# A change to a kernel

A Trainium2 kernel in raw Bass. Each change is traced through the code before it is run; then its result is given, and at the end why.

## The inputs

From the reference program:

~~~python
kernel_name = 'mk_flamingo_gated_d1_seqx_r4_0c01fd'
~~~

The reference program's inputs, by name, type and shape:

~~~text
x: float32 [16, 128, 256]
ctx_1024: float32 [16, 128, 256]
g_xattn: float32 [1]
g_ffn: float32 [1]
L0_xattn_igate_w: float32 [8, 768]
L0_xattn_igate_b: float32 [8]
L0_xattn_fgate_w: float32 [8, 768]
L0_xattn_fgate_b: float32 [8]
L0_xattn_norm_w: float32 [256]
L0_ffn_rw1: float32 [256, 1024]
L0_ffn_rb1: float32 [1024]
L0_ffn_rw2: float32 [1024, 8]
L0_ffn_rb2: float32 [8]
L0_ffn_ew1: float32 [8, 256, 1024]
L0_ffn_eb1: float32 [8, 1024]
L0_ffn_ew2: float32 [8, 1024, 256]
L0_ffn_eb2: float32 [8, 256]
~~~

## The kernel

This version passes the check below. Parts that the changes do not touch are left out, as marked.

~~~python
from contextlib import ExitStack
import numpy as np
import concourse.bass as bass
from concourse import mybir
ALU = mybir.AluOpType
ACT = mybir.ActivationFunctionType
AXX = mybir.AxisListType.X
F32 = mybir.dt.float32
F32R = mybir.dt.float32r
BF16 = mybir.dt.bfloat16
I32 = mybir.dt.int32
U32 = mybir.dt.uint32
P = 128
NB, S, C = 16, 128, 256
NH, DH = 8, 32
N = NB * S
H = 1024
NE, TOPK, CAP = 8, 2, 1024
KC = C // P
KH = H // P
PAIRS = NB // 2
TILES = (N * TOPK + NE * (P - 1)) // P
SLOTS = NE * CAP
EMPTY_ROW = SLOTS
UB = 3
WS = 3
AHEAD = 4
NX = NE + 1
EP = 6
EARLY = EP * 2 * P * TOPK // NE // P
assert TILES % UB == 0 and NB % 4 == 0 and PAIRS == NE
assert EARLY == UB and (N * TOPK - EARLY * P + NE * (P - 1)) // P <= TILES - EARLY
EPS_LN, EPS_DEN = 1e-5, 1e-6
SCALE = float(DH) ** -0.5
FAR = 1.0e30
DEN_MAX = 1.0e18
GW = 32
NG = P // GW
class Count:
    def __init__(self, sem):
        self.sem, self.n = sem, 0
    def inc(self, ins):
        ins.then_inc(self.sem, 1)
        self.n += 1
    def wait(self, eng):
        if self.n:
            eng.wait_ge(self.sem, self.n)
    def restart(self, eng):
        self.wait(eng)
        eng.sem_clear(self.sem)
        self.n = 0
T_ORDER = ((0, 2), (0, 3), (1, 2), (1, 3), (0, 0), (0, 1), (2, 2), (2, 3), (3, 2), (3, 3), (1, 0), (1, 1),
           (2, 0), (2, 1), (3, 0), (3, 1))
def copied(g, c):
    return T_ORDER.index((g, c)) + 1
def has(p):
    return 0 <= p < PAIRS
def reached(eng, sem, value):
    if isinstance(value, int) and value <= 0:
        return
    eng.wait_ge(sem, value)
LAG = 4
BODIES = PAIRS + LAG
GB = 4
def build(nc, x, ctx_in, g_x, g_f, wg, gb, norm_w, rw1, rb1t, rw2, rb2, ew1, eb1t, ew2, eb2,
          cst, tri_in, tokids, meta_init, out):
    def dram(name, shape, dt):
        return nc.dram_tensor(name, shape, dt, kind="Internal").ap()
# ... lines 69 to 71 left out
    with ExitStack() as stack:
        def sb(name, shape, dt=F32):
            return stack.enter_context(nc.sbuf_tensor(name, shape, dt))
        def sem(name):
            return stack.enter_context(nc.semaphore(name))
        ps = stack.enter_context(nc.psum_tensor("ps", [P, 8, 512], F32))
# ... lines 78 to 100 left out
        rb2_sb = sb("rb2_sb", [P, 1])
        b1 = sb("b1", [P, NX, KH])
        pairs = sb("pairs", [P, PAIRS, 8, C])
        arena_at = (nc.sbuf_base + 31) // 32 * 32
        sb("arena", [P, 4 * WS * KC * H])
        def part_at(name, shape, at, dt=F32):
            return nc.alloc_sbuf_tensor_at(name, shape, dt, offset=arena_at + at)
        W_BYTES = 4 * WS * KC * H
        LAST = 4 * (WS - 1) * KC * H
# ... lines 110 to 160 left out
        before = sb("before", [P, 2, NE], BF16)
# ... lines 162 to 186 left out
        sched_row, sched_code, sched_pos = (sched[:, q, :] for q in range(3))
        meta_g = sb("meta_g", [P, UB, 2], I32)
        meta_s = sb("meta_s", [P, UB, 2], I32)
        w_raw = pairs[:, 0:4, :, :].rearrange("p (s l) m c -> p s l (m c)", s=2)
        work = pairs[:, 4:8, :, :].rearrange("p a m c -> p (a m c)")
        b2 = work[:, 0:NX * C].rearrange("p (e c) -> p e c", e=NX)
        xg, y = (work[:, q:q + UB * C].rearrange("p (u c) -> p u c", u=UB) for q in (NX * C, NX * C + UB * C))
        h_sb = work[:, 4096:5120]
# ... lines 195 to 203 left out
        LGT = ps[:, 7, 0:2 * P]
        LG = ps[:, 7, 256:256 + 2 * NE].rearrange("p (b e) -> p b e", b=2)
        PFX = ps[:, 7, 384:384 + 2 * NE].rearrange("p (b e) -> p b e", b=2)
        CNT = ps[:, 7, 448:448 + NE]
        PLAN = ps[0:1, 7, 0:3 * P].rearrange("p (q t) -> p q t", q=3)
        T4 = ps[:, 5:7, 256:512].rearrange("p k (b t) -> p k b t", b=2)
        def VC(p):
            return ps[:, 6 if p in (5, 7) else 7, :].rearrange("p (b n) -> p b n", b=2)
        M0 = (ps[:, 5:7, :], ps[:, bass.ds(4, 2, 3), :])
        GTS = ps[:, 6, 0:NB * 16].rearrange("p (b n) -> p b n", b=NB)
        FC = ps[:, 2, 2 * P:3 * P]
        AT = ps[:, 3, 2 * P:3 * P]
        MT = ps[:, 5, 0:P]
        def RH(m):
            return ps[:, 5 + m % 2, 0:2 * P]
        def row_of(p, m):
            return pairs[:, bass.ds(p, 1), m, :].rearrange("p a c -> p (a c)")
        def qk_of(p, u, c):
            return pairs[:, p, 4 + 2 * u + c // 2, (c % 2) * P:(c % 2 + 1) * P]
        def v_of(b):
            return v_part[b // 6][:, b % 6, :, :]
        def qk_chunk(g, c):
            return (pairs[:, 2 * g:2 * g + 2, 4:8, :]
                    .rearrange("p a (u k) (d t) -> p a u k d t", u=2, d=2)[:, :, :, c // 2, c % 2, :])
        HP = ps[:, 0:2, :]
        HT = ps[:, 2:4, :].rearrange("p b (m t) -> p (b m) t", m=4)
        YP = ps[:, 4, 0:C]
        XT = ps[:, 5, 0:KC * P].rearrange("p (c t) -> p c t", c=KC)
# ... lines 232 to 237 left out
        round1_in = [sem(f"round1_in{part}") for part in range(2)]
        b2_in = sem("b2_in")
        rw1h_ready = sem("rw1h_ready")
        rw1l_ready = sem("rw1l_ready")
        w1h_ready = sem("w1h_ready")
        w1l_ready = sem("w1l_ready")
        w2h_ready = sem("w2h_ready")
        w2l_ready = sem("w2l_ready")
# ... lines 246 to 330 left out
        N_CST, N_NORM, N_LATE, SETUP = 2, 3, 6, 9
        block = stack.enter_context(nc.Block())
        def consts(eng):
            eng.wait_ge(cst_in, 16 * N_CST)
        def late_consts(eng):
            eng.wait_ge(late_in, 16 * N_LATE)
        def tile_code(eng, i):
            return eng.value_load(sched_code[0:1, bass.ds(i, 1)], min_val=0, max_val=3 * NX - 1)
        def place_of(code):
            return code % NX % WS
        def load_weights(eng, pos, expert, place, parts=(0, 1)):
            for part in parts:
                first = isinstance(pos, int) and pos < 2
                if not first:
                    eng.wait_ge(raw_in[part], 16 * pos)
                src, n = ((ew1, KC), (ew2, KH))[part]
                rows = w_raw[:, bass.ds(place, 1), part, :].rearrange("p a n -> p (a n)")
                rows = rows.rearrange("p (k n) -> p k n", k=n)
                w = src[bass.ds(expert, 1), :, :].rearrange("a (k p) n -> p (a k) n", p=P)
                if isinstance(pos, int) and pos == 0:
                    for q in range(2):
                        ks = slice(q * n // 2, (q + 1) * n // 2)
                        eng.dma_start(rows[:, ks, :], w[:, ks, :]).then_inc(raw_in[part], 16)
                else:
                    eng.dma_start(rows, w).then_inc(round1_in[part] if first else raw_in[part], 16)
        def raw_weights(place, part):
            return w_raw[:, bass.ds(place, 1), part, :].rearrange("p a n -> p (a n)")
        def split_weights(w, place):
            return w[:, bass.ds(place, 1), :, :].rearrange("p a k n -> p (a k n)")
        def pool_waits(pool, step, *conditions):
            step.wait(pool)
            for sm_, v in conditions:
                reached(pool, sm_, v)
            step.inc(pool.tensor_tensor(spare[:], half[:, 0:1], half[:, 0:1], ALU.add))
            pool.wait_ge(setup_pool, SETUP)
            for sm_, v in conditions:
                reached(pool, sm_, v)
        @block.sync
        def _(sp):
            def load_group(g):
                for p in (2 * g, 2 * g + 1):
                    for src, m, s in ((ctx_in, 2, ctx_in_s[g]), (x, 0, x_in[g])):
                        sp.dma_start(pairs[:, p, m:m + 2, :],
                                     src[2 * p:2 * p + 2, :, :].rearrange("b p c -> p b c")).then_inc(s, 16)
            sp.dma_start(cst_sb[:], cst).then_inc(ident_in, 16)
            load_group(0)
            load_group(1)
            for dst, src in ((w_gate, wg), (gate_b, gb.partition_broadcast(P))):
                sp.dma_start(dst[:], src).then_inc(cst_in, 16)
            load_group(2)
            load_group(3)
            sp.dma_start(tri[:], tri_in).then_inc(tri_in_s, 16)
            sp.dma_start(norm_sb[:], norm_w.partition_broadcast(P)).then_inc(norm_in, 16)
            sp.dma_start(g2[:, 0:1], g_x.partition_broadcast(P)).then_inc(norm_in, 16)
            sp.dma_start(g2[:, 1:2], g_f.partition_broadcast(P)).then_inc(norm_in, 16)
            sp.wait_ge(setup_pool, 4)
            for dst, src in ((tok_sb[:], tokids), (rb1_sb[:], rb1t),
                             (rw2_sb[:, :, 0:NE], rw2.rearrange("(m p) e -> p m e", p=P)),
                             (rb2_sb[0:NE, :], rb2.unsqueeze(1)), (b1[:, 1:NX, :], eb1t),
                             (hbuf[:].rearrange("p m t -> p (m t)").rearrange("p (k h) -> p k h", k=KC),
                              rw1.rearrange("(k p) h -> p k h", p=P))):
                sp.dma_start(dst, src).then_inc(late_in, 16)
            sp.dma_start(meta_tab, meta_init).then_inc(tables_init, 16)
            sp.wait_ge(setup_pool, 2)
            sp.dma_start(xf_tab[N:N + P, :], zeros[:]).then_inc(tables_init, 16)
            sp.dma_start(out[N:N + P, :], zeros[:]).then_inc(tables_init, 16)
            def load_m(p, u):
                sp.dma_start(m_bc[:, u, :], m_dram[2 * p + u:2 * p + u + 1, :].rearrange("a n -> (a n)")
                             .partition_broadcast(P)).then_inc(m_bc_in[u], 16)
            sp.wait_ge(m_ready, 1)
            sp.dma_start(m_dram.rearrange("b (h s) -> (b h) s", h=NH), m_sb[:]).then_inc(m_stored, 16)
            sp.wait_ge(m_stored, 16)
            for u in range(2):
                load_m(1, u)
            def body(j):
                p = j - 2
                if j and has(j + 1):
                    sp.wait_ge(d_ready, 2 * j + 1)
                    load_m(j + 1, 0)
                if has(p):
                    sp.wait_ge(xf_ready, p + 1)
                    sp.dma_start(out[p * 2 * P:(p + 1) * 2 * P, :].rearrange("(b p) c -> p b c", p=P),
                                 xr[:]).then_inc(rows_out, 16)
                    sp.dma_start(xf_tab[p * 2 * P:(p + 1) * 2 * P, :].rearrange("(b p) c -> p b c", p=P),
                                 xf[:, p % 2, :, :]).then_inc(rows_out, 16)
                if j and has(j + 1):
                    sp.wait_ge(d_ready, 2 * j + 2)
                    load_m(j + 1, 1)
                if p == 4:
                    load_weights(sp, 1, 0, 1)
            for j in range(PAIRS):
                body(j)
            sp.dma_start(b2[:, 1:NX, :].rearrange("p e c -> p (e c)"),
                         eb2.rearrange("e c -> (e c)").partition_broadcast(P)).then_inc(b2_in, 16)
            body(PAIRS)
            sp.wait_ge(top_ready, 1)
            top = sp.value_load(top_i[0:1, 0:1].bitcast(I32), min_val=0, max_val=NE - 1)
            load_weights(sp, 0, top, 0)
            sp.dma_start(b1[:, 0:1, :], eb1t[:, bass.ds(top, 1), :]).then_inc(b2_in, 16)
            body(PAIRS + 1)
            sp.dma_start(b2[:, 0, :], eb2[bass.ds(top, 1), :].rearrange("a c -> (a c)").partition_broadcast(P)).then_inc(b2_in, 16)
            for q in range(2):
                sp.wait_ge(slots_sent[q], 16 * 4 * EP // 2)
            top_rows = meta_tab[0:SLOTS, :].rearrange("(e c) a -> e c a", c=CAP)[bass.ds(top, 1), :, :]
            for dst, s in ((meta_g, metag_in), (meta_s, metas_in)):
                for i in range(EARLY):
                    sp.dma_start(dst[:, i, :], top_rows[:, i * P:(i + 1) * P, :].rearrange("e c a -> (e c) a")).then_inc(s[i], 16)
            sp.wait_ge(gathered[EARLY - 1], 16)
            sp.wait_ge(w1l_ready, 1)
            load_weights(sp, 2, 1, 0, (0,))
            for q in range(2):
                sp.wait_ge(slots_sent[q], 16 * 4 * PAIRS // 2)
            sp.wait_ge(sched_ready, 1)
            def load_meta(i, u, dst, s):
                row = sp.value_load(sched_row[0:1, bass.ds(i, 1)], min_val=0, max_val=SLOTS)
                return row, lambda: sp.dma_start(dst[:, u, :], meta_tab[bass.ds(row, P), :]).then_inc(s, 16)
            def for_gather(i, u, j):
                _, load = load_meta(i, u, meta_g, metag_in[u])
                reached(sp, gathered[u], 16 * j)
                load()
            def for_scatter(i, u, j):
                _, load = load_meta(i, u, meta_s, metas_in[u])
                reached(sp, scattered[u], 16 * j)
                load()
            def refill(i, part):
                e = sp.value_load(sched_pos[0:1, bass.ds(i, 1)], min_val=0, max_val=NX - 5)
                sp.wait_ge((w1l_ready, w2l_ready)[part], e + 3)
                load_weights(sp, e + 4, e + 3, e % 2, (part,))
            def tile_body(j, left):
                before_code = tile_code(sp, UB * j - 1)
                for u in range(UB):
                    i = UB * j + u
                    code = tile_code(sp, i)
                    if left is None or u + AHEAD < left:
                        for_gather(i + AHEAD, (u + AHEAD) % UB, j + (u + AHEAD) // UB)
                    for_scatter(i, u, j)
                    with sp.If(before_code >= 2 * NX):
                        refill(i - 1, 1)
                    with sp.If(code >= 2 * NX):
                        refill(i, 0)
                    before_code = code
            for i in range(EARLY, EARLY + AHEAD):
                for_gather(i, i % UB, i // UB)
            sp.wait_ge(w2l_ready, 1)
            load_weights(sp, 2, 1, 0, (1,))
            for part, ready in enumerate((w1l_ready, w2l_ready)):
                sp.wait_ge(ready, 2)
                load_weights(sp, 3, 2, 1, (part,))
            sp.wait_ge(w1l_ready, 3)
            load_weights(sp, 4, 3, 0, (0,))
            with sp.Fori(1, TILES // UB - 2) as j:
                tile_body(j, None)
            tile_body(TILES // UB - 2, 2 * UB)
            tile_body(TILES // UB - 1, UB)
# ... lines 485 to 489 left out
        def _(pe):
# ... lines 491 to 509 left out
            def gates_back(g):
                pe.wait_ge(gT_ready, g + 1)
                for u in range(GB):
                    ins = pe.matmul(GTS[:, GB * g + u, :], gT[:, g, u * P:(u + 1) * P], fold[:],
                                    start=True, stop=True)
                return ins
# ... lines 516 to 576 left out
            def logits_back(p):
                pe.wait_ge(lgT_ready, p + 1)
                for b in range(2):
                    ins = pe.matmul(LG[:, b, :], lgT[:, b, :], fold[:, 0:NE], start=True, stop=True)
                ins.then_inc(lg_done, 1)
# ... lines 582 to 596 left out
            def body(j):
                def hidden(p, *chunks):
                    if has(p):
                        for m in chunks:
                            router_hidden(p, m)
                if j and has(j):
                    scores(j, 0)
                hidden(j - 3, 4)
                if has(j - 4) and j <= PAIRS:
                    prefix(j - 4)
                hidden(j - 3, 5)
                if has(j - 1):
                    pv(j - 1, 1)
                hidden(j - 3, 6, 7)
                if j == 2:
                    busy_array(12)
                if has(j):
                    scores(j, 1)
                if has(j - 3):
                    router_logits(j - 3)
                if has(j - 2):
                    router_T(j - 2)
                if has(j - 3):
                    logits_back(j - 3)
                if has(j):
                    pv(j, 0)
                if j < 2:
                    center_v(4 + 2 * j)
                    center_v(5 + 2 * j)
                hidden(j - 2, 0, 1, 2)
                if has(j - 3) and j >= PAIRS:
                    prefix(j - 3)
                hidden(j - 2, 3)
            pe.wait_ge(ident_in, 16)
            def first_maxima(u, part):
# ... lines 632 to 641 left out
                else:
# ... lines 643 to 647 left out
                    ins.then_inc(m0_done, 1)
            def busy_bank(out, n):
                for q in range(n):
                    pe.matmul(out, tri[:, 1, :], tri[:].rearrange("p a n -> p (a n)"), start=True, stop=True)
# ... lines 652 to 675 left out
            first_maxima(0, 0)
            busy_bank(ps[:, 4, 0:2 * P], 8)
            pe.wait_ge(lf_ready, 1)
            pe.matmul(AT, lf[:].rearrange("p b h -> p (b h)"), triu_neg[:], start=False, stop=True).then_inc(at_done, 1)
            pe.matmul(FC, triu_neg[:], lf[:].rearrange("p b h -> p (b h)"), start=True, stop=True).then_inc(f_done, 1)
            first_maxima(1, 0)
            busy_bank(ps[:, 0, 2 * P:4 * P], 6)
            first_maxima(0, 1)
            first_maxima(1, 1)
# ... lines 685 to 688 left out
            def x_transpose(i, u, j):
                pe.wait_ge(gathered[u], 16 * (j + 1))
                reached(pe, xTl_ready, i)
                for c in range(KC):
                    ins = pe.transpose(XT[:, c, :], xg[:, u, c * P:(c + 1) * P], ident[:])
                ins.then_inc(xt_done, 1)
            def layer1(i, code):
                pe.wait_ge(xTl_ready, i + 1)
                pe.wait_ge(w1l_ready, code % NX + 1)
                reached(pe, h_act, i)
                terms = [(t, w, k) for t, w in ((xTh, w1h), (xTh, w1l), (xTl, w1h)) for k in range(KC)]
                for n in range(2):
                    for q, (t, w, k) in enumerate(terms):
                        ins = pe.matmul(HP[:, n, :], t[:, k, :],
                                        w[:, bass.ds(place_of(code), 1), k, n * 512:(n + 1) * 512].rearrange("p a n -> p (a n)"),
                                        start=(q == 0), stop=(q == len(terms) - 1))
                ins.then_inc(l1_done, 1)
            def h_transpose(i):
                pe.wait_ge(h_act, i + 1)
                reached(pe, hpre_ready, 2 * i)
                for m in range(KH):
                    ins = pe.transpose(HT[:, m, :], h_sb[:, m * P:(m + 1) * P], ident[:])
                ins.then_inc(ht_done, 1)
            def layer2(i, code, chunks=range(KH)):
                pe.wait_ge(w2l_ready, code % NX + 1)
                reached(pe, yb_ready, i)
                for m in chunks:
                    if m % 4 == 0:
                        pe.wait_ge(hTl_ready, 2 * i + m // 4 + 1)
                    for t, w in ((hTh, w2h), (hTh, w2l), (hTl, w2h)):
                        first, last = m == 0 and (t, w) == (hTh, w2h), m == KH - 1 and t is hTl
                        ins = pe.matmul(YP, t[:, m, :],
                                        w[:, bass.ds(place_of(code), 1), m, :].rearrange("p a n -> p (a n)"),
                                        start=first, stop=last)
                if KH - 1 in chunks:
                    ins.then_inc(l2_done, 1)
            def plan_rows():
                pe.wait_ge(plan_ready, 1)
                for q in range(3):
                    ins = pe.matmul(PLAN[:, q, :], plan[:, q:q + 1], ident[:], start=True, stop=True)
                ins.then_inc(plan_done, 1)
            def tile_body(j, last):
                for u in range(UB):
                    i = UB * j + u
                    before_code = tile_code(pe, i - 1)
                    next_code = None if last and u == UB - 1 else tile_code(pe, i + 1)
                    if next_code is not None:
                        x_transpose(i + 1, (u + 1) % UB, j + (u + 1) // UB)
                    if next_code is None:
                        layer2(i - 1, before_code, range(KH // 2))
                        h_transpose(i)
                        layer2(i - 1, before_code, range(KH // 2, KH))
                    else:
                        layer2(i - 1, before_code)
                        h_transpose(i)
                        layer1(i + 1, next_code)
            busy_bank(ps[:, 6, 0:2 * P], 36)
            x_transpose(0, 0, 0)
            layer1(0, 0)
            for i in range(EARLY):
                x_transpose(i + 1, (i + 1) % UB, (i + 1) // UB)
                if i:
                    layer2(i - 1, 0)
                h_transpose(i)
                if i == 0:
                    plan_rows()
                if i + 1 < EARLY:
                    layer1(i + 1, 0)
                else:
                    pe.wait_ge(sched_ready, 1)
                    layer1(i + 1, tile_code(pe, i + 1))
            with pe.Fori(1, TILES // UB - 1) as j:
                tile_body(j, False)
            tile_body(TILES // UB - 1, True)
            busy_bank(ps[:, 6, 0:2 * P], 8)
            layer2(TILES - 1, tile_code(pe, TILES - 1))
        @block.vector
        def _(ve):
            chain = Count(dve_step)
            def link(ins):
                chain.inc(ins)
                chain.wait(ve)
            def both(first, second):
                chain.inc(first)
                link(second)
            def x_of(g, u):
                return pairs[:, 2 * g + u // 2, u % 2, :]
            def group_var(g):
                ve.wait_ge(x_in[g], 32)
                reached(ve, xn_ready, GB * (g - 1))
                for u in range(GB):
                    chain.inc(ve.bn_stats(stats[:, u, :], x_of(g, u)))
                chain.wait(ve)
                for u in range(GB):
                    chain.inc(ve.bn_aggr(mv[:, g % 2, u, :], stats[:, u, :]))
                chain.wait(ve)
                ve.tensor_scalar(vare[:, g % 2, :], mv[:, g % 2, :, 1], EPS_LN, None, ALU.add).then_inc(var_x, 1)
            def norm_group(g):
                ve.wait_ge(rstd_x, g + 1)
                if g > 1:
                    ve.wait_ge(t_done, copied(g - 2, 1))
                for u in range(GB):
                    ve.tensor_scalar(xn[:, g % 2, u, :], x_of(g, u), mv[:, g % 2, u, 0:1],
                                     rstd[:, g % 2, u:u + 1], ALU.subtract, ALU.mult).then_inc(xn_ready, 1)
            def copy_gates(g):
                ve.wait_ge(gates_done, g + 1)
                ve.tensor_copy(gT[:, g, :], ps[:, 4 + g % 2, :]).then_inc(gT_ready, 1)
# ... lines 796 to 824 left out
            def o_pair(p):
                return o_sb[:, p % 2, :, :, :].rearrange("p b h d -> p (b h) d")
            def over_d(a):
                return a.unsqueeze(2).broadcast_to([P, 16, DH])
            def rest_of_xfT(p):
                ve.wait_ge(xfT_ready, p + 1)
                ve.tensor_tensor(xfTl, ps[:, 5:7, 256:512],
                                 xfTh.bitcast(F32), ALU.subtract).then_inc(xfTl_ready, 1)
            def rest_of_rw1():
                late_consts(ve)
                ve.wait_ge(rw1h_ready, 1)
                ve.tensor_tensor(rw1l.rearrange("p k h -> p (k h)"), hbuf[:].rearrange("p m t -> p (m t)"),
                                 rw1h.rearrange("p k h -> p (k h)").bitcast(F32), ALU.subtract).then_inc(rw1l_ready, 1)
            def round_w1(e, place):
                ve.wait_ge(raw_in[0], 32)
                ve.tensor_copy(split_weights(w1h, place), raw_weights(e % 2, 0)).then_inc(w1h_ready, 1)
# ... lines 841 to 850 left out
            def rest_of_w1(e, place):
                ve.wait_ge(w1h_ready, e + 1)
                ve.tensor_tensor(split_weights(w1l, place), raw_weights(e % 2, 0),
                                 split_weights(w1h, place).bitcast(F32), ALU.subtract).then_inc(w1l_ready, 1)
            def rest_of_w2(e, place):
                ve.wait_ge(w2h_ready, e + 1)
                ve.tensor_tensor(split_weights(w2l, place), raw_weights(e % 2, 1),
                                 split_weights(w2h, place).bitcast(F32), ALU.subtract).then_inc(w2l_ready, 1)
            def square_sums(p):
                ve.wait_ge(sq_ready, 2 * (p + 1))
                ve.tensor_reduce(vs[:], sq[:].rearrange("p b h d -> p (b h) d"), AXX, ALU.add).then_inc(sq_used, 1)
# ... lines 862 to 869 left out
            def head_var(p):
                ve.wait_ge(sq_used, p + 1)
                ve.scalar_tensor_tensor(vh[:], vs[:], 1.0 / DH, den2[:], ALU.mult, ALU.add).then_inc(var_h, 1)
            def weigh_heads(p):
                ve.tensor_tensor(og[:].rearrange("p (b h) d -> p b h d", b=2), o_sb[:, p % 2, :, :, 0:DH],
                                 normg[:].rearrange("p (h d) -> p h d", h=NH).unsqueeze(1)
                                 .broadcast_to([P, 2, NH, DH]), ALU.mult).then_inc(o_used, 1)
            def scale_heads(p):
                ve.wait_ge(o_used, p + 1)
                ve.wait_ge(rstd_h, p + 1)
                reached(ve, rows_out, 32 * p)
                link(ve.tensor_tensor(xr[:].rearrange("p b (h d) -> p (b h) d", h=NH), og[:], over_d(rs[:]), ALU.mult))
            def residual(p):
                ve.tensor_tensor(xr[:], xr[:], pairs[:, p, 0:2, :], ALU.add).then_inc(xr_ready, 1)
            def res_var(p):
                ve.wait_ge(xr_ready, p + 1)
                both(ve.bn_stats(stats[:, 0, :], xr[:, 0, :]), ve.bn_stats(stats[:, 1, :], xr[:, 1, :]))
                both(ve.bn_aggr(mv[:, 0, 0, :], stats[:, 0, :]), ve.bn_aggr(mv[:, 0, 1, :], stats[:, 1, :]))
                ve.tensor_scalar(vare[:, 0, 0:2], mv[:, 0, 0:2, 1], EPS_LN, None, ALU.add).then_inc(var_r, 1)
# ... lines 889 to 931 left out
            def body(j):
                if has(j):
                    weigh(j, 0)
                if j == 0:
                    floors(0)
                    ve.wait_ge(tanh_ready, 1)
                    link(ve.tensor_scalar(normg[:], norm_sb[:], tg[:, 0:1], None, ALU.mult))
                if j == 1:
                    ve.wait_ge(nme_ready, 1)
                if has(j - 2):
                    norm_res(j - 2)
                if has(j - 1):
                    square_sums(j - 1)
                    denominators(j - 1)
                    head_var(j - 1)
                if has(j - 4) and j not in (PAIRS + 1, PAIRS + 2):
                    place(j - 4)
                if j == PAIRS + 2:
                    rest_of_w1(0, 0)
                if has(j - 1):
                    weigh_heads(j - 1)
                if has(j - 2):
                    rest_of_xfT(j - 2)
                if has(j - 3):
                    choose(j - 3)
                if has(j):
                    weigh(j, 1)
                if j == 0:
                    floors(1)
                if has(j - 1):
                    scale_heads(j - 1)
                if has(j - 3):
                    mark(j - 3)
                if has(j - 1):
                    residual(j - 1)
                    res_var(j - 1)
                if has(j - 3):
                    shares(j - 3)
                if j in (PAIRS, PAIRS + 1):
                    place(j - 3)
                if j == PAIRS + 1:
                    round_w1(0, 0)
                if j - 3 == EP - 1:
                    fullest()
# ... lines 976 to 996 left out
            for j in range(BODIES):
                body(j)
            def plan_tiles():
                link(ve.scalar_tensor_tensor(cnt[:, 1:NX], top_n[:], float(CAP), done_rows[:], ALU.min, ALU.subtract))
                link(ve.tensor_tensor(blk[:], cnt[:].unsqueeze(2).broadcast_to([P, NX, 8]),
                                      blk_thr.unsqueeze(1).broadcast_to([P, NX, 8]), ALU.is_gt))
                link(ve.tensor_reduce(nblk[:], blk[:], AXX, ALU.add))
                link(ve.tensor_tensor_scan(end[:], ones_r[:], nblk[:], 0.0, ALU.mult, ALU.add))
                chain.inc(ve.tensor_scalar(ge[:], end[:], tile_of, None, ALU.is_le))
                link(ve.tensor_tensor(start[:], end[:], nblk[:], ALU.subtract))
                chain.inc(ve.scalar_tensor_tensor(base[:], start[:], -float(P), first_row[:], ALU.mult, ALU.add))
                chain.inc(ve.scalar_tensor_tensor(inr[:], start[:], tile_of, ge[:], ALU.is_le, ALU.subtract))
                chain.inc(ve.scalar_tensor_tensor(aft[:], start[:], tile_of, follows, ALU.is_equal, ALU.mult))
                link(ve.tensor_reduce(plan[:, 2:3], ge[:, 0:NE], AXX, ALU.add))
                chain.inc(ve.tensor_reduce(asum[:], aft[:], AXX, ALU.add))
                link(ve.scalar_tensor_tensor(rowc[:], base[:], row_of_tile, inr[:], ALU.add, ALU.mult))
                chain.inc(ve.tensor_tensor(plan[:, 1:2], asum[:], plan[:, 2:3], ALU.add))
                link(ve.tensor_reduce(rsum[:], rowc[:], AXX, ALU.add))
                ve.scalar_tensor_tensor(plan[:, 0:1], ge[:, NE:NX], float(EMPTY_ROW), rsum[:],
                                        ALU.mult, ALU.add).then_inc(plan_ready, 1)
            def plan_to_ints():
                ve.wait_ge(plan_done, 1)
                ve.tensor_copy(sched[:], PLAN[:, :, 0:TILES]).then_inc(sched_ready, 1)
            def rest_of_x(i):
                ve.wait_ge(xT_ready, i + 1)
                ve.tensor_tensor(xTl[:].rearrange("p k t -> p (k t)"), ps[:, 5, 0:KC * P],
                                 xTh[:].rearrange("p k t -> p (k t)").bitcast(F32), ALU.subtract).then_inc(xTl_ready, 1)
            def bias_h(i, e):
                for q in range(2):
                    if q == 0:
                        ve.wait_ge(ht_done, i + 1)
                    ms = slice(4 * q, 4 * q + 4)
                    ve.tensor_tensor(hpre[:, ms, :], HT[:, ms, :],
                                     b1[:, bass.ds(e, 1), ms].rearrange("p a m -> p (a m)").unsqueeze(2)
                                     .broadcast_to([P, 4, P]), ALU.add).then_inc(hpre_ready, 1)
            def rest_of_h(i):
                for q in range(2):
                    ve.wait_ge(hT_ready, 2 * i + q + 1)
                    ms = slice(4 * q, 4 * q + 4)
                    ve.scalar_tensor_tensor(hTl[:, ms, :], hpre[:, ms, :], 0.0, hTh[:, ms, :].bitcast(F32),
                                            ALU.max, ALU.subtract).then_inc(hTl_ready, 1)
            def bias_y(i, e):
                ve.wait_ge(l2_done, i + 1)
                reached(ve, y_ready, i)
                ve.tensor_tensor(yb, YP, b2[:, bass.ds(e, 1), :].rearrange("p a c -> p (a c)"),
                                 ALU.add).then_inc(yb_ready, 1)
            def tile_body(j, last):
                before_code = tile_code(ve, UB * j - 1)
                for u in range(UB):
                    i = UB * j + u
                    code = tile_code(ve, i)
                    if not (last and u == UB - 1):
                        rest_of_x(i + 1)
                    if last and u == UB - 1:
                        ve.wait_ge(hTl_ready, 2 * i)
                        bias_h(i, code % NX)
                        bias_y(i - 1, before_code % NX)
                    else:
                        bias_y(i - 1, before_code % NX)
                        bias_h(i, code % NX)
                    rest_of_h(i)
                    with ve.If(before_code >= NX):
                        rest_of_w2(before_code % NX + 2, place_of(before_code + 2))
                    with ve.If(code >= NX):
                        rest_of_w1(code % NX + 2, place_of(code + 2))
                    before_code = code
            rest_of_x(0)
            rest_of_w2(0, 0)
            plan_tiles()
            ve.wait_ge(b2_in, 48)
            for i in range(EARLY):
                rest_of_x(i + 1)
                if i:
                    bias_y(i - 1, 0)
                bias_h(i, 0)
                if i == 0:
                    plan_to_ints()
                rest_of_h(i)
                if i == 0:
                    rest_of_w1(1, 1)
                if i == 1:
                    rest_of_w2(1, 1)
                if i == 2:
                    rest_of_w1(2, 2)
            ve.wait_ge(sched_ready, 1)
            with ve.Fori(1, TILES // UB - 1) as j:
                tile_body(j, False)
            tile_body(TILES // UB - 1, True)
            bias_y(TILES - 1, tile_code(ve, TILES - 1) % NX)
        @block.scalar
        def _(act):
            def copy_T(g, *chunks):
                for c in chunks:
                    act.wait_ge(t_done, copied(g, c))
                    act.activation(qk_chunk(g, c), ps[:, c, :].rearrange("p (a u t) -> p a u t", a=2, u=2),
                                   ACT.Copy).then_inc(qkT_ready, 1)
            def copy_v(p):
                act.wait_ge(vc_done, p + 1)
                for u in range(2):
                    ins = act.activation(v_of(2 * p + u)[:, :, 0:DH],
                                         VC(p)[:, u, :].rearrange("p (h d) -> p h d", h=NH), ACT.Copy)
                ins.then_inc(v_ready, 1)
            def decay(p, u):
                if p:
                    act.wait_ge(masked, 2 * p + u - 1)
                else:
                    act.wait_ge(m0_done, u + 1)
                    act.wait_ge(a_ready, 1)
                reached(act, pv_done, 2 * p + u - 1)
                for h in range(NH):
                    src = m_bc[:, u, h * S:(h + 1) * S] if p else M0[u][:, h // 4, h % 4 * P:(h % 4 + 1) * P]
                    ins = act.activation(d_sb[:, u, h * S:(h + 1) * S], src, ACT.Exp,
                                         bias=a_sb[:, 2 * p + u, h:h + 1], scale=-1.0)
                ins.then_inc(d_ready, 1)
            def copy_o(p, u):
                act.wait_ge(pv_done, 2 * p + u + 1)
                reached(act, o_used, p - 1)
                act.activation(o_sb[:, p % 2, u, :, :].rearrange("p (g h) d -> p g (h d)", g=2), O2,
                               ACT.Copy).then_inc(o_ready, 1)
            def square_o(p, u):
                act.wait_ge(pv_done, 2 * p + u + 1)
                reached(act, sq_used, p)
                act.activation(sq[:, u, :, :].rearrange("p (g h) d -> p g h d", g=2), O4[:, :, :, 0:DH],
                               ACT.Square).then_inc(sq_ready, 1)
            def copy_xfT(p):
                act.wait_ge(xf_t_done, p + 1)
                reached(act, rh_done, KH * p)
                act.activation(xfTh, ps[:, 5:7, 256:512], ACT.Copy).then_inc(xfT_ready, 1)
            def copy_lgT(p):
                act.wait_ge(lgT_done, p + 1)
                reached(act, lg_done, p)
                act.activation(lgT[:].rearrange("p b t -> p (b t)"), LGT, ACT.Identity,
                               bias=rb2_sb[:, 0:1]).then_inc(lgT_ready, 1)
            def relu(p, m):
                act.wait_ge(rh_done, KH * p + m + 1)
                reached(act, lgT_done, p)
                if p == 0 and m == 0:
                    act.wait_ge(rw1l_ready, 1)
                act.activation(hbuf[:, m, :], RH(m), ACT.Relu, bias=rb1_sb[:, m:m + 1]).then_inc(rh_ready, 1)
            def split_rw1():
                late_consts(act)
                act.activation(rw1h.rearrange("p k h -> p (k h)"), hbuf[:].rearrange("p m t -> p (m t)"),
                               ACT.Copy).then_inc(rw1h_ready, 1)
            def split_off(part, e, place):
                if isinstance(e, int) and e == 1:
                    act.wait_ge(round1_in[part], 16)
                else:
                    act.wait_ge(raw_in[part], 16 * (e + 1))
                w, ready = ((w1h, w1h_ready), (w2h, w2h_ready))[part]
                act.activation(split_weights(w, place), raw_weights(e % 2, part), ACT.Copy).then_inc(ready, 1)
            def split_off_half(part, e, place, half_of):
                act.wait_ge(raw_in[part], 32)
                w, ready = ((w1h, w1h_ready), (w2h, w2h_ready))[part]
                cols = slice(half_of * KC * H // 2, (half_of + 1) * KC * H // 2)
                ins = act.activation(split_weights(w, place)[:, cols], raw_weights(e % 2, part)[:, cols], ACT.Copy)
                if half_of:
                    ins.then_inc(ready, 1)
            def gate_exp(p):
                act.wait_ge(diff_ready, p + 1)
                act.activation(ee[:], dd[:], ACT.Exp).then_inc(ee_ready, 1)
            def body(j):
                def relus(p, *chunks):
                    if has(p):
                        for m in chunks:
                            relu(p, m)
                if j and has(j):
                    decay(j, 0)
                if j in (1, 2):
                    copy_v(2 + 2 * j)
                    copy_v(3 + 2 * j)
                relus(j - 3, 4, 5)
                if has(j - 1):
                    square_o(j - 1, 1)
                    copy_o(j - 1, 1)
                relus(j - 3, 6, 7)
                if has(j - 3):
                    copy_lgT(j - 3)
                if j == PAIRS + 2:
                    split_off_half(1, 0, 0, 0)
                    split_off_half(1, 0, 0, 1)
                if has(j - 2):
                    copy_xfT(j - 2)
                if j and has(j):
                    decay(j, 1)
                relus(j - 2, 0)
                if has(j - 3):
                    gate_exp(j - 3)
                relus(j - 2, 1)
                if has(j):
                    copy_o(j, 0)
                    square_o(j, 0)
                relus(j - 2, 2, 3)
            copy_T(0, 2, 3)
            copy_T(1, 2, 3)
            copy_T(0, 0, 1)
            copy_v(0)
            copy_T(2, 2, 3)
            copy_v(1)
            copy_T(3, 2, 3)
            copy_T(1, 0, 1)
            copy_v(2)
            copy_T(2, 0, 1)
            copy_T(3, 0, 1)
            act.wait_ge(norm_in, 16 * N_NORM)
            act.activation(tg[:], g2[:], ACT.Tanh).then_inc(tanh_ready, 1)
            act.wait_ge(setup_pool, 6)
            act.wait_ge(nab_ready, 1)
            act.activation(ex[:], nab[:], ACT.Exp).then_inc(ex_ready, 1)
            act.wait_ge(ex_ready, 1)
            act.activation(lp[:], ex[:], ACT.Ln, bias=1.0).then_inc(lp_ready, 1)
            act.activation(act_warm[:], half[:, 0:1], ACT.Exp)
            copy_v(3)
            split_rw1()
            decay(0, 0)
            decay(0, 1)
            act.wait_ge(fm_ready, 1)
            act.activation(nm[:].rearrange("p b (g r) -> p b r g", g=2),
                           fm[:].rearrange("p b (r g) -> p b r g", g=2), ACT.Exp, scale=-1.0).then_inc(nm_ready, 1)
            act.wait_ge(setup_pool, SETUP)
            for j in range(BODIES):
                body(j)
            act.wait_ge(rh_done, KH * PAIRS)
            split_off(0, 1, 1)
            split_off(1, 1, 1)
            def copy_x(i):
                act.wait_ge(xt_done, i + 1)
                reached(act, l1_done, i)
                act.activation(xTh[:].rearrange("p k t -> p (k t)"), ps[:, 5, 0:KC * P], ACT.Copy).then_inc(xT_ready, 1)
            def copy_h(i):
                act.wait_ge(l1_done, i + 1)
                reached(act, ht_done, i)
                act.activation(h_sb, HP.rearrange("p b n -> p (b n)"), ACT.Copy).then_inc(h_act, 1)
            def relu_h(i):
                for q in range(2):
                    act.wait_ge(hpre_ready, 2 * i + q + 1)
                    if q == 0:
                        reached(act, l2_done, i)
                    ms = slice(4 * q, 4 * q + 4)
                    act.activation(hTh[:, ms, :], hpre[:, ms, :], ACT.Relu).then_inc(hT_ready, 1)
            def gate_y(i, u, j):
                act.wait_ge(yb_ready, i + 1)
                act.wait_ge(metas_in[u], 16 * (j + 1))
                act.activation(y[:, u, :], yb, ACT.Copy,
                               scale=meta_s[:, u, 1:2].bitcast(F32)).then_inc(y_ready, 1)
            def tile_body(j, last):
                for u in range(UB):
                    i = UB * j + u
                    code = tile_code(act, i)
                    copy_h(i)
                    if not (last and u == UB - 1):
                        copy_x(i + 1)
                    with act.If(code >= NX):
                        split_off(0, code % NX + 2, place_of(code + 2))
                    if last and u == UB - 1:
                        relu_h(i)
                        gate_y(i - 1, (u - 1) % UB, j if u else j - 1)
                    else:
                        gate_y(i - 1, (u - 1) % UB, j if u else j - 1)
                        relu_h(i)
                    with act.If(code >= NX):
                        split_off(1, code % NX + 2, place_of(code + 2))
            copy_x(0)
            for i in range(EARLY):
                copy_h(i)
                copy_x(i + 1)
                if i == 2:
                    split_off(0, 2, 2)
                if i:
                    gate_y(i - 1, i - 1, 0)
                relu_h(i)
                if i == 2:
                    split_off(1, 2, 2)
            act.wait_ge(sched_ready, 1)
            with act.Fori(1, TILES // UB - 1) as j:
                tile_body(j, False)
            tile_body(TILES // UB - 1, True)
            gate_y(TILES - 1, UB - 1, TILES // UB - 1)
        @block.gpsimd
        def _(pool):
            pool.memset(zeros[:], 0.0).then_inc(setup_pool, 1)
            pool.memset(w_gc[:], 0.0).then_inc(setup_pool, 1)
            pool.memset(rw2_sb[:], 0.0).then_inc(setup_pool, 1)
            pool.memset(rb2_sb[:], 0.0).then_inc(setup_pool, 1)
            pool.memset(before[:], 0.0).then_inc(setup_pool, 1)
            step = Count(pool_step)
            def power(dst, src, n, var_sem, rstd_sem, value):
                pool.wait_ge(var_sem, value)
                pool.tensor_tensor(dst, src, half[:, 0:n], ALU.pow).then_inc(rstd_sem, 1)
            def causal(p, u):
                pool_waits(pool, step, (m_bc_in[u], 16 * p))
                pool.affine_select(out=m_bc[:, u, :].rearrange("p (h s) -> p h s", h=NH),
                                   in_=m_bc[:, u, :].rearrange("p (h s) -> p h s", h=NH),
                                   pattern=[[0, NH], [1, S]], compare_op=ALU.is_ge, fill=FAR,
                                   base=0, channel_multiplier=-1).then_inc(masked, 1)
            def send_slots(p):
                pool_waits(pool, step, (slots_ready, p + 1))
                for q in range(4):
                    pool.indirect_dma_start(
                        meta_tab, bass.IndirectOffsetOnAxis(slot_i[:].bitcast(U32)[:, p % 2, q:q + 1], 0),
                        meta[:, p % 2, q, :], None, bounds_check=SLOTS - 1, oob_is_err=False).then_inc(slots_sent[p % 2], 16)
            def body(j):
                if j and has(j):
                    causal(j, 1)
                if has(j - 1):
                    power(rs[:], vh[:], 16, var_h, rstd_h, j)
                if has(j + 1):
                    causal(j + 1, 0)
                if has(j - 4) and j != PAIRS + 2:
                    send_slots(j - 4)
                if has(j - 1):
                    power(rstd[:, 0, 0:2], vare[:, 0, 0:2], 2, var_r, rstd_r, j)
            pool.memset(half[:], -0.5).then_inc(setup_pool, 1)
            pool.wait_ge(setup_pool, 6)
            for g in range(NB // GB):
                power(rstd[:, g % 2, :], vare[:, g % 2, :], GB, var_x, rstd_x, g + 1)
                if g < len(v_part):
                    pool.memset(v_part[g][:, :, :, DH], 1.0).then_inc(setup_pool, 1)
            pool.wait_ge(setup_dve, 1)
            pool.wait_ge(tables_init, 48)
            step.restart(pool)
            def gather(i, u, j):
                pool_waits(pool, step, (metag_in[u], 16 * (j + 1)), (xt_done, i - 2))
                pool.indirect_dma_start(xg[:, u, :], None, xf_tab,
                                        bass.IndirectOffsetOnAxis(meta_g[:, u, 0:1].bitcast(U32), 0),
                                        bounds_check=N + P - 1, oob_is_err=True).then_inc(gathered[u], 16)
            def scatter(i, u, j):
                v, jj = (u - 1) % UB, (j if u else j - 1)
                pool_waits(pool, step, (y_ready, i + 1), (scattered[v], 16 * (jj + 1)))
                pool.indirect_dma_start(out, bass.IndirectOffsetOnAxis(meta_s[:, u, 0:1].bitcast(U32), 0),
                                        y[:, u, :], None, bounds_check=N + P - 1, oob_is_err=True,
                                        compute_op=ALU.add).then_inc(scattered[u], 16)
            def tile_body(j, first, left):
                for u in range(UB):
                    i = UB * j + u
                    if left is None or u + AHEAD < left:
                        gather(i + AHEAD, (u + AHEAD) % UB, j + (u + AHEAD) // UB)
                    if not (first and u == 0):
                        scatter(i - 1, (u - 1) % UB, j if u else j - 1)
                step.restart(pool)
            for j in range(BODIES):
                body(j)
                if j == PAIRS + 2:
                    send_slots(j - 4)
                    pool.wait_ge(rows_out, 32 * PAIRS)
                    for i in range(EARLY):
                        gather(i, i, 0)
            for i in range(EARLY, AHEAD):
                gather(i, i % UB, i // UB)
            step.restart(pool)
            tile_body(0, True, None)
            with pool.Fori(1, TILES // UB - 2) as j:
                tile_body(j, False, None)
            tile_body(TILES // UB - 2, False, 2 * UB)
            tile_body(TILES // UB - 1, False, UB)
            scatter(TILES - 1, UB - 1, TILES // UB - 1)
_INS = ["x", "ctx_1024", "g_xattn", "g_ffn", "wg", "gb", "L0_xattn_norm_w", "L0_ffn_rw1", "rb1t",
        "L0_ffn_rw2", "L0_ffn_rb2", "L0_ffn_ew1", "eb1t", "L0_ffn_ew2", "L0_ffn_eb2",
        "cst", "tri", "tokids", "meta_init"]
def kernel(**inputs):
    import numpy as _np
    import ml_dtypes
    import concourse.bacc as _bacc
    from concourse import mybir as _mybir
    from concourse.bass_utils import run_bass_kernel_spmd as _run
    a = {k: _np.asarray(v) for k, v in inputs.items()}
    order = [(hh % 2) * 4 + hh // 2 for hh in range(NH)]
    w = _np.concatenate([a["L0_xattn_igate_w"][order], a["L0_xattn_fgate_w"][order]])
    a["wg"] = w.reshape(2 * NH, 6, P).transpose(2, 1, 0)
    a["gb"] = _np.concatenate([a["L0_xattn_igate_b"][order], a["L0_xattn_fgate_b"][order]])
    a["rb1t"] = a["L0_ffn_rb1"].reshape(KH, P).T
    a["eb1t"] = a["L0_ffn_eb1"].reshape(NE, KH, P).transpose(2, 0, 1)
    cst = _np.zeros((P, 464), _np.float32)
    cst[:, 0:P] = _np.eye(P)
    cst[:, P:2 * P] = -_np.triu(_np.ones((P, P)))
    cst[:, 256:264] = _np.arange(NE)
    cst[:, 264:272] = _np.arange(8) * P
    cst[:, 264] = -1
    cst[:, 272:280] = _np.arange(NE) * CAP
    cst[:, 280] = _np.arange(P) - (EARLY - 1)
    cst[:, 281] = P * cst[:, 280]
    cst[:, 282:282 + NX] = NX * ((_np.arange(NX) + 2 < NX) + 0.0 + (_np.arange(NX) + 4 < NX))
    cst[:, 320:336] = _np.tile(_np.eye(GW, 16), (NG, 1))
    cst[:, 336:464] = _np.eye(P) - _np.kron(_np.eye(P // DH), _np.ones((DH, DH))) / DH
    a["cst"] = cst
    tri = _np.ones((P, 2, P), _np.float32)
    tri[:, 0, :] = _np.triu(_np.ones((P, P)), 1)
    a["tri"] = tri.astype(ml_dtypes.bfloat16)
    a["tokids"] = (_np.arange(NB)[None, :] * P + _np.arange(P)[:, None]).astype(_np.int32)
    meta_init = _np.zeros((SLOTS + P, 2), _np.int32)
    meta_init[:, 0] = N + _np.arange(SLOTS + P) % P
    a["meta_init"] = meta_init
    nc = _bacc.Bacc("TRN2", target_bir_lowering=False, num_devices=1)
    arrays, args = {}, []
    for name in _INS:
        v = _np.ascontiguousarray(a[name])
        arrays[f"in_{name}_dram"] = v
        args.append(nc.dram_tensor(f"in_{name}_dram", v.shape, _mybir.dt.from_np(v.dtype), kind="ExternalInput").ap())
    out = nc.dram_tensor("out_0_dram", (N + P, C), _mybir.dt.float32, kind="ExternalOutput").ap()
# ... lines 1395 to 1398 left out
~~~

## The check

Each version is built for the chip and then run in the instruction-level simulator with its race detector on. The run must end, and the outputs must be finite and agree with the reference within bounds. A version can fail by a data race, a semaphore race, a deadlock, NaN or inf, wrong values, a read of memory that it has not written, or a refusal by the build. The simulator fills memory that was never written with NaN and refuses most reads of bytes that still belong to an earlier tile. The race detector takes semaphore waits and drains, with what follows from them, as order. Queue order serves between TensorE's matmuls and transposes, except in the row-tile case below; on another engine it does not order a compute instruction's write after an earlier compute instruction's read, whatever the distance. It also counts as data races, when nothing orders them, two engines on one PSUM bank and 32-partition quadrant, reads included; two matmuls from different row tiles of one tiling mode into one bank and quadrant; and two Pool instructions in which different Q7 cores both read or both write the same 16 partitions, the cores being counted from each operand's start partition. A wait on an engine's compute instruction covers its earlier compute instructions. Most reads of SBUF or PSUM bytes last written under another tensor's name are refused, padding included.

## Change 1, to the kernel above

~~~diff
--- before.py
+++ after.py
@@ -425,16 +425,18 @@
             body(PAIRS)
             sp.wait_ge(top_ready, 1)
             top = sp.value_load(top_i[0:1, 0:1].bitcast(I32), min_val=0, max_val=NE - 1)
-            load_weights(sp, 0, top, 0)
-            sp.dma_start(b1[:, 0:1, :], eb1t[:, bass.ds(top, 1), :]).then_inc(b2_in, 16)
+            load_weights(sp, 0, top, 0, (0,))
             body(PAIRS + 1)
-            sp.dma_start(b2[:, 0, :], eb2[bass.ds(top, 1), :].rearrange("a c -> (a c)").partition_broadcast(P)).then_inc(b2_in, 16)
             for q in range(2):
                 sp.wait_ge(slots_sent[q], 16 * 4 * EP // 2)
             top_rows = meta_tab[0:SLOTS, :].rearrange("(e c) a -> e c a", c=CAP)[bass.ds(top, 1), :, :]
             for dst, s in ((meta_g, metag_in), (meta_s, metas_in)):
                 for i in range(EARLY):
                     sp.dma_start(dst[:, i, :], top_rows[:, i * P:(i + 1) * P, :].rearrange("e c a -> (e c) a")).then_inc(s[i], 16)
+                if dst is meta_g:
+                    load_weights(sp, 0, top, 0, (1,))
+            sp.dma_start(b1[:, 0:1, :], eb1t[:, bass.ds(top, 1), :]).then_inc(b2_in, 16)
+            sp.dma_start(b2[:, 0, :], eb2[bass.ds(top, 1), :].rearrange("a c -> (a c)").partition_broadcast(P)).then_inc(b2_in, 16)
             sp.wait_ge(gathered[EARLY - 1], 16)
             sp.wait_ge(w1l_ready, 1)
             load_weights(sp, 2, 1, 0, (0,))
@@ -742,7 +744,7 @@
                         layer2(i - 1, before_code)
                         h_transpose(i)
                         layer1(i + 1, next_code)
-            busy_bank(ps[:, 6, 0:2 * P], 36)
+            busy_bank(ps[:, 6, 0:2 * P], 16)
             x_transpose(0, 0, 0)
             layer1(0, 0)
             for i in range(EARLY):
@@ -1061,8 +1063,8 @@
                         rest_of_w1(code % NX + 2, place_of(code + 2))
                     before_code = code
             rest_of_x(0)
+            plan_tiles()
             rest_of_w2(0, 0)
-            plan_tiles()
             ve.wait_ge(b2_in, 48)
             for i in range(EARLY):
                 rest_of_x(i + 1)
@@ -1172,8 +1174,7 @@
                 if has(j - 3):
                     copy_lgT(j - 3)
                 if j == PAIRS + 2:
-                    split_off_half(1, 0, 0, 0)
-                    split_off_half(1, 0, 0, 1)
+                    split_off(0, 1, 1)
                 if has(j - 2):
                     copy_xfT(j - 2)
                 if j and has(j):
@@ -1216,8 +1217,6 @@
             for j in range(BODIES):
                 body(j)
             act.wait_ge(rh_done, KH * PAIRS)
-            split_off(0, 1, 1)
-            split_off(1, 1, 1)
             def copy_x(i):
                 act.wait_ge(xt_done, i + 1)
                 reached(act, l1_done, i)
@@ -1256,6 +1255,8 @@
                     with act.If(code >= NX):
                         split_off(1, code % NX + 2, place_of(code + 2))
             copy_x(0)
+            split_off_half(1, 0, 0, 0)
+            split_off_half(1, 0, 0, 1)
             for i in range(EARLY):
                 copy_h(i)
                 copy_x(i + 1)
@@ -1264,6 +1265,8 @@
                 if i:
                     gate_y(i - 1, i - 1, 0)
                 relu_h(i)
+                if i == 0:
+                    split_off(1, 1, 1)
                 if i == 2:
                     split_off(1, 2, 2)
             act.wait_ge(sched_ready, 1)
@@ -1288,9 +1291,9 @@
                                    in_=m_bc[:, u, :].rearrange("p (h s) -> p h s", h=NH),
                                    pattern=[[0, NH], [1, S]], compare_op=ALU.is_ge, fill=FAR,
                                    base=0, channel_multiplier=-1).then_inc(masked, 1)
-            def send_slots(p):
+            def send_slots(p, blocks=(0, 1, 2, 3)):
                 pool_waits(pool, step, (slots_ready, p + 1))
-                for q in range(4):
+                for q in blocks:
                     pool.indirect_dma_start(
                         meta_tab, bass.IndirectOffsetOnAxis(slot_i[:].bitcast(U32)[:, p % 2, q:q + 1], 0),
                         meta[:, p % 2, q, :], None, bounds_check=SLOTS - 1, oob_is_err=False).then_inc(slots_sent[p % 2], 16)
@@ -1336,10 +1339,10 @@
             for j in range(BODIES):
                 body(j)
                 if j == PAIRS + 2:
-                    send_slots(j - 4)
                     pool.wait_ge(rows_out, 32 * PAIRS)
                     for i in range(EARLY):
                         gather(i, i, 0)
+                    send_slots(j - 4)
             for i in range(EARLY, AHEAD):
                 gather(i, i % UB, i // UB)
             step.restart(pool)
~~~

### Trace

1. Hunks in order.
 - SP: the part-1 load of position 0, and the `b1`/`b2` top-expert loads, move after the `slots_sent` waits and the `meta_g` loads (`raw_in[1]`, `b2_in`).
 - PE: `busy_bank` on bank 6 goes from 36 to 16 matmuls.
 - VE: `plan_tiles()` precedes `rest_of_w2(0, 0)`.
 - ACT body at `j == PAIRS + 2`: the two `split_off_half(1, 0, 0, ·)` become `split_off(0, 1, 1)` (`w1h` place 1, `w1h_ready`).
 - ACT after the bodies: both `split_off(·, 1, 1)` go. The halves follow `copy_x(0)`, and `split_off(1, 1, 1)` follows `relu_h(0)`.
 - Pool: `send_slots` gains a `blocks` argument, and the call for p = 6 moves behind the early gathers.

2. SP counts. `load_weights(sp, 0, top, 0, (1,))` has `pos == 0`, so it issues two DMAs of 16 each and `raw_in[1]` reaches 32. `split_off_half` waits for 32, the full sum, so the partial completions do not matter. Position 2, part 1, waits `raw_in[1]` >= 32 and `w2l_ready` >= 1. `b2_in` still receives 16 + 16 + 16 = 48, and VE waits 48. These counts agree.

3. Does the moved SP load close a cycle? SP waits `slots_sent[q]` >= 16*4*6/2 = 192. Pairs 0 to 5 supply three calls of four DMAs per parity, 12*16 = 192, in Pool bodies 4 to 9. Those precede the early gathers on Pool. The gathers need `metag_in`, which SP issues right after its wait. They also need `rows_out` >= 256, which SP feeds from `body(PAIRS + 1)` or earlier. SP then loads part 1 without depending on ACT. No cycle stands here.

4. Pool reorder. `send_slots(6)` now runs after three gathers, and p = 7 follows in body 11, j - 4 = 7. SP's later wait is 16*4*8/2 = 256 per parity, and SP reaches that wait only after `gathered[EARLY - 1]` and `w1l_ready` >= 1. The first does not need `send_slots(6)`. VE `place(7)` at body 11 reuses parity 1, not parity 0. Default `blocks` sends the same four DMAs. The count holds.

5. VE and ACT around the second layer. `rest_of_w2(0, 0)` waits `w2h_ready` >= 1, incremented by the second half on ACT after `copy_x(0)`. `copy_x(0)` waits `xt_done` >= 1, which PE gives once `gathered[0]` lands. `w2h_ready` value 2 comes from `split_off(1, 1, 1)` after `relu_h(0)`, which needs `hpre_ready` from `bias_h(0, 0)`. VE reaches that after `rest_of_x(1)`, and `copy_x(1)` precedes `relu_h(0)` on ACT. Value 3 comes at i == 2. All three are on ACT in order, each wait in order, so `w2h_ready` is sound. `plan_tiles` needs nothing of `w2`. PE `layer2(0, 0)` waits `w2l_ready` >= 1, given before the loop on VE. No stall.

6. Which engines increment `w1h_ready`? `round_w1(0, 0)` on VE at body 9 makes the increment meant as value 1: `ve.tensor_copy(split_weights(w1h, place), …).then_inc(w1h_ready, 1)`. `split_off(0, 1, 1)` on ACT makes the one meant as value 2, and now sits in ACT body 10. `rest_of_w1(0, 0)` on VE body 10 runs `ve.wait_ge(w1h_ready, e + 1)` with e = 0, so it needs only 1. Is ACT's increment ordered after VE's?

7. The old order, by hand. The old `split_off(0, 1, 1)` followed all of ACT body 10, including `gate_exp(7)`, which does `act.wait_ge(diff_ready, 8)`. The eighth `diff_ready` should come from the `choose`/`mark` group for pair 7, in VE body 10 behind `rest_of_w1(0, 0)`. A wait on that instruction covers the VE work before it, so `w1h_ready` was already 1 and its waiter had passed.

8. The new order. In ACT body 10 (j = 10) the order is `relus(7, 4, 5)`, `relus(7, 6, 7)`, `copy_lgT(7)`, `split_off(0, 1, 1)`, and `gate_exp(7)` only later. `split_off` itself waits `round1_in[0]` >= 16, from the load SP issued at p == 4, in `body(6)`. That does not involve `top` or `raw_in[0]`. So neither of its own conditions names `round_w1`.

9. Could the preceding waits imply it? `relu(7, 7)` waits `rh_done` >= 64, and `copy_lgT(7)` waits `lgT_done` >= 8 from PE's `router_logits(7)`. The PE inputs are `hidden(7, …)`, which needs `xfTl_ready` from `rest_of_xfT(7)`. In VE body 9 that comes before `place(6)` and `round_w1(0, 0)`. PE body 9 also runs `prefix(6)`, fed by the marks of pair 6, again earlier than `round_w1`.

10. A stronger candidate: `LGT`, `LG` and `PFX` all lie in bank 7, so `router_logits(7)` presumably waits for VE's read of `PFX` in `shares(6)`. VE issues `shares(6)` and `place(6)` before `round_w1(0, 0)`, so even that wait stops short. Between `round_w1(0, 0)` and `rest_of_w1(0, 0)` VE has only the tail of body 9. `choose(7)` follows `logits_back(7)`, which PE issues after `router_logits(7)`, so it cannot feed `lgT_done` 8. The waits of `router_logits` and `place` are not printed, so this chain is closed only as far as the printed lines go.

11. Consequence. `round_w1` waits on the late-chosen expert's weights, `raw_in[0]` >= 32, while ACT's source landed earlier. ACT's increment may therefore be the first, and `w1h_ready` >= 1 can be met by either engine. `rest_of_w1(0, 0)` would then have no proof that `w1h` place 0 is written. VE order alone does not give it: the Trainium skill's VectorE page says the DRAIN does not make a same-engine read-after-write safe.

12. Remaining places. `rest_of_w1(1, 1)` waits 2, so both increments are in. The removed halves took no wait that `split_off(0, 1, 1)` could reuse, since their `raw_in[1]` wait concerned part 1. The arena's overlay on router buffers is left out. `relu(7, 7)` before the split already waits `rh_done` >= 64, the value the old line required. Fewer `busy_bank` matmuls remove no wait.

13. Weighing. The counts, queues and slot traffic close. The open place is `w1h_ready`: two engines increment it, unordered on the printed lines, while a wait for 1 stands on it. That is ambiguous on the semaphore before it is a data race on `w1h`, so a semaphore race is forecast. The residual doubt is an unseen wait that would order ACT behind `round_w1`.

Verdict before the run: it fails with a semaphore race (chance of passing: 14 in 100).

### Result

The version failed with a semaphore race.

~~~text
SemaphoreRace: Activation (I-6276) increments semaphore 112:w1h_ready from 1 to 2 and is not ordered after DVE (I-4837)'s wait for it >= 1, which can be met by DVE (I-4835) (incremented it to 1) and also by this update: on hardware the wait may pass after either.
~~~

## Trying a fix

Steps 6 to 11 found it. DVE I-4835 is `round_w1(0, 0)`, I-4837 follows the wait of `rest_of_w1(0, 0)`, and Activation I-6276 is the moved `split_off(0, 1, 1)`. Ordering ACT after value 1 of `w1h_ready` suffices and keeps the early split.

~~~diff
--- before.py
+++ after.py
@@ -1175,4 +1175,5 @@
                     copy_lgT(j - 3)
                 if j == PAIRS + 2:
+                    act.wait_ge(w1h_ready, 1)
                     split_off(0, 1, 1)
                 if has(j - 2):
~~~

ACT's increment now follows `round_w1`, the one increment that the wait for 1 counts, so only VE can meet that wait. `round_w1` sits in VE body 9 behind SP's `raw_in[0]` loads and needs nothing from this split, so no cycle appears. Totals stay. The remaining risk is that `w1h` place 1 overlays a router buffer on left-out lines that VE still uses in body 10, or that another moved operation hides a second race. Chance of passing: 77 in 100.

The patched version passed the check.

The run confirms that ordering ACT's increment behind `round_w1(0, 0)` closes the race, and that no second fault shows; the patched version was not run on a chip. The patch cures the fault with one wait. It gives up the overlap of `split_off(0, 1, 1)` with `round_w1(0, 0)`. The remaining hunks passed together with it, none tested alone.

## Why change 1 failed

The rule that decides is the race detector's: an increment that a wait for at least a count did not count, but that could also help to meet it, has to be ordered after that wait, or after the increments that the wait counted. The patch supplies the second order.

In the passing kernel the same call came after all bodies, behind `gate_exp(7)`. The count awaited there likely comes from VE work behind `rest_of_w1(0, 0)`, though `choose` is left out.

A chip could be harmed: with ACT first, VE may read `w1h` place 0 before its own copy has landed, and the Trainium skill's VectorE page says the DRAIN does not make that safe. That case was not run.

The trace in hindsight. Steps 6 to 11 decided it, chiefly 8. The recounts hold: 12*16 = 192 and 16*4*8/2 = 256 for `slots_sent`, 8*7 + 7 + 1 = 64 for `rh_done`, 48 for `b2_in`, 32*8 = 256 for `rows_out`.

Step 7 rests on the left-out `choose` and `mark` for who raises `diff_ready`. Steps 9 and 10 rest partly on the left-out `router_hidden`, `router_logits` and on `place`; the bank 7 link in step 10 is a guess. The result settles step 10's doubt: no unseen wait orders ACT's update after VE's wait or after the increment that it counts. Steps 2 to 5 found no fault in the other moves, and the patched version, which keeps them, passed.

To carry over. When a call that increments a semaphore shared by two or more engines moves earlier, list the waits it used to stand behind. For each wait on that semaphore that does not count its increment, check that the increment is still ordered after that wait, or after the increments which that wait counts.
